# A change to a kernel

A Trainium2 kernel in Tile for eight cores. Each change is traced through the code before it is run; then its result is given, and at the end why.

## The inputs

From the reference program:

~~~python
kernel_name = 'mk_adaln_d1_jaxref_r8_cfa9b4'
~~~

The reference program's inputs, by name, type and shape, before any split over the cores:

~~~text
L0_attn_x: bfloat16 [16, 256, 128]
L0_attn_w_qkv: bfloat16 [128, 3072]
L0_attn_w_o: bfloat16 [1024, 128]
L0_attn_log_p: bfloat16 [16, 1, 1]
L0_attn_log_a: bfloat16 [16, 1, 1]
L0_attn_w1: bfloat16 [32, 32]
L0_attn_b1: bfloat16 [32]
L0_attn_w2: bfloat16 [32, 16]
L0_attn_b2: bfloat16 [16]
L0_ffn_gate_w: bfloat16 [8, 128]
L0_ffn_lb_bias: bfloat16 [8]
L0_ffn_expert_gate_w: bfloat16 [8, 64, 128]
L0_ffn_expert_up_w: bfloat16 [8, 64, 128]
L0_ffn_expert_down_w: bfloat16 [8, 128, 64]
L0_ffn_shared_gate_w: bfloat16 [128, 128]
L0_ffn_shared_up_w: bfloat16 [128, 128]
L0_ffn_shared_down_w: bfloat16 [128, 128]
L0_c: bfloat16 [16, 128]
L0_wmod: bfloat16 [128, 768]
~~~

## The kernel

This version passes the check below.

~~~python
import ml_dtypes
import numpy as np
import concourse.bass as bass
from concourse import mybir
F32 = mybir.dt.float32
BF = mybir.dt.bfloat16
HF = mybir.dt.float16
A = mybir.ActivationFunctionType
OP = mybir.AluOpType
AX = mybir.AxisListType
PSUM = bass.MemoryType.PSUM
BIG = 1e30
def input_shard_spec():
    m = ("core_a", "core_b", "hbm")
    return {"L0_attn_x": (m, None, None), "L0_c": (m, None)}
def _tables():
    d = np.arange(64)
    inv = 1.0 / 10000.0 ** (np.arange(0, 64, 2, dtype=np.float32) / 64.0)
    ang = np.arange(256, dtype=np.float32)[None, :] * inv[d % 32][:, None].astype(np.float32)
    cos, sin = np.cos(ang), np.sin(ang)
    sin = np.where((d < 32)[:, None], -sin, sin)
    cos, sin = np.tile(cos, (2, 1)), np.tile(sin, (2, 1))
    p = np.arange(128)
    m = np.arange(256)
    dist8 = np.abs(p[:, None] % 8 + 248 - m[None, :])
    future = np.where(m[None, :] - 248 > p[:, None] % 8, -BIG, 0.0)
    dist4 = np.abs(p[:, None] % 4 + 252 - np.arange(260)[None, :])
    cf = np.concatenate([dist8, future, dist4], 1).astype(np.float32)
    m2 = np.arange(259)[None, :]
    row = 4 * (p[:, None] % 4) + p[:, None] // 64
    cg = np.concatenate([np.abs(row + 242 - m2), np.where(m2 - 242 > row, -BIG, 0.0), np.abs(4 * (p[:, None] % 4) + 243 - m2)], 1).astype(np.float32)
    ident = np.eye(128)
    e8 = (p[:, None] == p[None, :] // 8) * 1.0
    e4 = (p[:, None] == p[None, :] % 64 // 4) * 1.0
    f4 = (p[:, None] == p[None, :] // 4) * 1.0
    mask8 = (p[:, None] % 8 == np.arange(8)[None, :]) * 1.0
    mask2 = np.concatenate([(p[:, None] % 4 + 4 * h == np.arange(8)[None, :]) * 1.0 for h in range(2)], 1)
    mask4 = (p[:, None] % 4 == np.arange(4)[None, :]) * 1.0
    cb = np.concatenate([ident, cos * 0.125, cos, sin * 0.125, sin, e8, e4, f4, mask8, mask2, mask4], 1)
    ex1 = (np.arange(8)[:, None] == np.arange(512)[None, :] // 64) * 1.0
    exn = np.where(np.arange(8)[:, None] == np.arange(512)[None, :] // 64, -BIG, 0.0)
    return cf, cg, cb.astype(np.float16), np.concatenate([exn, ex1], 1).astype(ml_dtypes.bfloat16)
def kernel(tc, ins, outs):
    nc = tc.nc
    x, c = ins["L0_attn_x"], ins["L0_c"]
    cf_np, cg_np, cb_np, exn_np = _tables()
    cf_d = nc.inline_tensor(cf_np, name="tab_f")
    cg_d = nc.inline_tensor(cg_np, name="tab_g")
    cb_d = nc.inline_tensor(cb_np, name="tab_b")
    exn_d = nc.inline_tensor(exn_np, name="tab_x")
    out = outs[0]
    with (
        tc.tile_pool(name="one", bufs=1) as one,
        tc.tile_pool(name="two", bufs=2) as two,
        tc.tile_pool(name="dram", bufs=1, space=bass.MemoryType.DRAM) as dram,
        tc.tile_pool(name="pS", bufs=3, space=PSUM) as pS,
        tc.tile_pool(name="pH", bufs=3, space=PSUM) as pH,
        tc.tile_pool(name="pM", bufs=2, space=PSUM) as pM,
        tc.manual_schedule(engines={mybir.EngineType.Activation, mybir.EngineType.SP}),
    ):
        def misc(dt=F32, n=512):
            return pM.tile([128, n], dt, name="misc", tag="misc")
        def hbank():
            return pH.tile([128, 512], F32, name="hb", tag="hb")
        def sbank():
            return pS.tile([128, 512], F32, name="S", tag="S")
        nc.scalar.preload_act_table_set("natural_log_exp_and_others")
        xs = one.tile([128, 2, 2, 128], BF, name="xs")
        wqkv = one.tile([128, 3072], BF, name="wqkv")
        cT = one.tile([128, 2], BF, name="cT")
        wmod = one.tile([128, 768], BF, name="wmod")
        cbt = one.tile([128, cb_np.shape[1]], HF, name="cbt")
        cft = one.tile([128, cf_np.shape[1]], F32, name="cft")
        prm = one.tile([16, 3], BF, name="prm")
        w1a = one.tile([16, 32], BF, name="w1a")
        w1b = one.tile([16, 32], BF, name="w1b")
        w2 = one.tile([32, 16], BF, name="w2")
        b1t = one.tile([128, 32], BF, name="b1t")
        b1c = one.tile([32, 1], BF, name="b1c")
        nc.sync.dma_start(out=xs[:].rearrange("p b k h -> p (b k) h"), in_=x[:, :, :].flatten_outer_dims().rearrange("(n p) h -> p n h", p=128))
        nc.scalar.dma_start(out=cT[:], in_=c[:, :].rearrange("b h -> h b"))
        nc.sync.dma_start(out=cbt[:], in_=cb_d[:, :])
        nc.scalar.dma_start(out=wqkv[:, 1024:2048], in_=ins["L0_attn_w_qkv"][:, 1024:2048])
        nc.sync.dma_start(out=wmod[:], in_=ins["L0_wmod"][:, :])
        nc.scalar.dma_start(out=wqkv[:, 0:1024], in_=ins["L0_attn_w_qkv"][:, 0:1024])
        nc.sync.dma_start(out=prm[:, 0:1], in_=ins["L0_attn_log_p"][:, 0, :])
        nc.sync.dma_start(out=prm[:, 1:2], in_=ins["L0_attn_log_a"][:, 0, :])
        nc.sync.dma_start(out=prm[:, 2:3], in_=ins["L0_attn_b2"][:].unsqueeze(1))
        nc.sync.dma_start(out=w1a[:], in_=ins["L0_attn_w1"][0:16, :])
        nc.sync.dma_start(out=w1b[:], in_=ins["L0_attn_w1"][16:32, :])
        nc.sync.dma_start(out=w2[:], in_=ins["L0_attn_w2"][:, :])
        nc.sync.dma_start(out=cft[:], in_=cf_d[:, :])
        nc.sync.dma_start(out=b1t[64:65, :], in_=ins["L0_attn_b1"][:].unsqueeze(0))
        nc.sync.dma_start(out=wqkv[:, 2048:3072], in_=ins["L0_attn_w_qkv"][:, 2048:3072])
        wo = one.tile([128, 8, 128], BF, name="wo")
        nc.sync.dma_start(out=b1c[:], in_=ins["L0_attn_b1"][:].unsqueeze(1))
        cgt = [one.tile([128, 259], F32, name=f"cg{i}", tag=f"T{15 - i}") for i in range(3)]
        for i in range(3):
            nc.sync.dma_start(out=cgt[i][:], in_=cg_d[:, 259 * i:259 * i + 259])
        nc.sync.dma_start(out=wo[:], in_=ins["L0_attn_w_o"][:, :].rearrange("(k p) h -> p k h", p=128))
        wg = one.tile([128, 5, 128], BF, name="wg")
        wu = one.tile([128, 5, 128], BF, name="wu")
        wd = one.tile([128, 8, 64], BF, name="wd")
        wds = one.tile([128, 128], BF, name="wds")
        nc.sync.dma_start(out=wg[:, 0:4, :], in_=ins["L0_ffn_expert_gate_w"][:, :, :].rearrange("(k e) i h -> (e i) k h", e=2))
        nc.sync.dma_start(out=wg[:, 4, :], in_=ins["L0_ffn_shared_gate_w"][:, :])
        nc.sync.dma_start(out=wu[:, 0:4, :], in_=ins["L0_ffn_expert_up_w"][:, :, :].rearrange("(k e) i h -> (e i) k h", e=2))
        nc.sync.dma_start(out=wu[:, 4, :], in_=ins["L0_ffn_shared_up_w"][:, :])
        nc.sync.dma_start(out=wd[:], in_=ins["L0_ffn_expert_down_w"][:, :, :].rearrange("e h i -> h e i"))
        nc.sync.dma_start(out=wds[:], in_=ins["L0_ffn_shared_down_w"][:, :])
        exn = one.tile([128, 1024], BF, name="exn")
        nc.gpsimd.memset(exn[:].bitcast(F32), 0.0)
        nc.sync.dma_start(out=exn[0:8, :], in_=exn_d[:, :])
        gw = one.tile([8, 128], BF, name="gw")
        nc.sync.dma_start(out=gw[:], in_=ins["L0_ffn_gate_w"][:, :])
        lb = one.tile([1, 8], BF, name="lb")
        nc.sync.dma_start(out=lb[:], in_=ins["L0_ffn_lb_bias"][:].unsqueeze(0))
        o = 0
        def cut(n):
            nonlocal o
            r = cbt[:, o:o + n]
            o += n
            return r
        ident, cosqh, coskh, sinq, sink = cut(128), cut(256), cut(256), cut(256), cut(256)
        e8, e4, f4, mask8, mask2, mask4 = cut(128), cut(128), cut(128), cut(8), cut(16), cut(4)
        dist8, future, dist4 = cft[:, 0:256], cft[:, 256:512], cft[:, 512:772]
        QZ = one.tile([128, 32, 4, 48], HF, name="QZ")
        QY = one.tile([128, 16, 8, 32], HF, name="QY")
        Kr = one.tile([128, 8, 2, 256], HF, name="Kr")
        Va = one.tile([128, 2, 2, 16, 65], HF, name="Va")
        NP = 3
        Pt = [one.tile([128, 2, 256], HF, name=f"Pt{i}") for i in range(NP)]
        identb = one.tile([128, 128], BF, name="identb")
        nc.vector.tensor_copy(identb[:], ident)
        eps = one.tile([128, 1], F32, name="eps")
        nc.vector.memset(eps[:], -0.5)
        def layernorm(src, dst, n, act=False):
            st = two.tile([128, n, 6], F32, name="st")
            mv = two.tile([128, n, 2], F32, name="mv")
            for i in range(n):
                nc.vector.bn_stats(st[:, i, :], src[:, i, :])
            for i in range(n):
                nc.vector.bn_aggr(mv[:, i, :], st[:, i, :])
            ve = two.tile([128, n], F32, name="ve")
            nc.vector.tensor_scalar(ve[:], mv[:, :, 1], 1e-5, None, OP.add)
            rs = two.tile([128, n], F32, name="rs")
            if act:
                nc.scalar.activation(rs[:], ve[:], A.Ln)
                nc.scalar.activation(rs[:], rs[:], A.Exp, scale=-0.5)
            else:
                nc.gpsimd.tensor_tensor(rs[:], ve[:], eps[:, 0:1].broadcast_to([128, n]), OP.pow)
            for i in range(n):
                nc.vector.tensor_scalar(dst[:, i, :], src[:, i, :], mv[:, i, 0:1], rs[:, i:i + 1], OP.subtract, OP.mult)
        ec = one.tile([128, 2], F32, name="ec")
        nc.scalar.activation(ec[:], cT[:], A.Exp, scale=-1.0)
        nc.vector.tensor_scalar(ec[:], ec[:], 1.0, None, OP.add)
        nc.vector.reciprocal(ec[:], ec[:])
        sc = one.tile([128, 2], HF, name="sc")
        nc.vector.tensor_tensor(sc[:], ec[:], cT[:], OP.mult)
        xh = one.tile([128, 4, 128], HF, name="xh")
        layernorm(xs.rearrange("p b k h -> p (b k) h"), xh, 4, True)
        for q in range(4):
            nc.gpsimd.memset(QZ[:, 8 * q:8 * q + 8].bitcast(F32), 0.0)
        nc.gpsimd.memset(Va[:, :, :, :, 64:65], 1.0)
        for t in Pt:
            nc.gpsimd.memset(t[:].bitcast(F32), 0.0)
        for q in range(2):
            nc.gpsimd.memset(QY[:, 8 * q:8 * q + 8].bitcast(F32), 0.0)
        pm = misc()
        for i, ch in enumerate((0, 1, 3, 4)):
            nc.tensor.matmul(pm[:, 2 * i:2 * i + 2], wmod[:, ch * 128:ch * 128 + 128], sc[:], start=True, stop=True)
        modT = one.tile([128, 4, 2], F32, name="modT")
        pmv = pm[:, 0:8].rearrange("p (i b) -> p i b", b=2)
        nc.vector.tensor_copy(modT[:], pmv)
        nc.vector.tensor_scalar(modT[:, 1, :], pmv[:, 1, :], 1.0, None, OP.add)
        nc.vector.tensor_scalar(modT[:, 3, :], pmv[:, 3, :], 1.0, None, OP.add)
        wsw = one.tile([128, 2048], BF, name="wsw")
        wv = wqkv[:, 0:2048].rearrange("p (c s d) -> p c s d", s=2, d=32)
        sv = wsw.rearrange("p (c s d) -> p c s d", s=2, d=32)
        for c0 in (16, 0):
            nc.vector.tensor_copy(sv[:, c0:c0 + 16, 0, :], wv[:, c0:c0 + 16, 1, :])
            nc.vector.tensor_copy(sv[:, c0:c0 + 16, 1, :], wv[:, c0:c0 + 16, 0, :])
        hT = one.tile([128, 2, 2, 128], HF, name="hT")
        px = misc(HF, 1024)
        for i in range(4):
            nc.tensor.transpose(px[:, i * 128:i * 128 + 128], xh[:, i, :], ident)
        pxv = px[:, 0:512].rearrange("p (b k t) -> p b k t", k=2, b=2)
        for b in range(2):
            nc.vector.tensor_scalar(hT[:, :, b, :], pxv[:, b, :, :], modT[:, 1, b:b + 1], modT[:, 0, b:b + 1], OP.mult, OP.add)
        KF = one.tile([128, 256], F32, name="KF")
        KT4 = one.tile([128, 260], HF, name="KT4")
        W1S = one.tile([128, 2, 32, 4], HF, name="W1S")
        W2S = one.tile([128, 2, 16, 8], HF, name="W2S")
        W1K = one.tile([128, 32, 4], HF, name="W1K")
        KG = one.tile([128, 259], F32, name="KG")
        NX = 3
        XK = [one.tile([128, 4, 2, 256], HF, name=f"XK{i}") for i in range(NX)]
        W1C = one.tile([128, 32, 4], HF, name="W1C")
        W2C = one.tile([128, 16, 4], HF, name="W2C")
        b1p = one.tile([128, 1], F32, name="b1p")
        pp2 = one.tile([128, 3], F32, name="pp2")
        npc2 = one.tile([128, 1], F32, name="npc2")
        l4b = two.tile([128, 259], F32, name="l4b", tag="t1", bufs=4)
        def tables():
            pw = misc()
            nc.tensor.matmul(pw[:, 0:32], e8[0:16, :], w1a[:], start=True, stop=True)
            nc.tensor.matmul(pw[0:64, 32:64], e4[0:16, 0:64], w1b[:], start=True, stop=True, skip_group_check=True)
            nc.tensor.matmul(pw[:, 64:80], f4[0:32, :], w2[:], start=True, stop=True, skip_group_check=True)
            for hf in range(2):
                nc.vector.tensor_tensor(
                    W1S[:, hf], pw[:, 0:32].unsqueeze(2).broadcast_to([128, 32, 4]),
                    mask8[:, 4 * hf:4 * hf + 4].unsqueeze(1).broadcast_to([128, 32, 4]), OP.mult)
                nc.vector.tensor_tensor(
                    W2S[:, hf], pw[:, 64:80].unsqueeze(2).broadcast_to([128, 16, 8]),
                    mask2[:, 8 * hf:8 * hf + 8].unsqueeze(1).broadcast_to([128, 16, 8]), OP.mult)
            nc.vector.tensor_tensor(
                W1K[0:64], pw[0:64, 32:64].unsqueeze(2).broadcast_to([64, 32, 4]),
                mask4[0:64].unsqueeze(1).broadcast_to([64, 32, 4]), OP.mult)
            pe = misc()
            nc.tensor.matmul(pe[:, 0:3], e8[0:16, :], prm[:], start=True, stop=True)
            nc.tensor.matmul(pe[0:64, 3:6], e4[0:16, 0:64], prm[:], start=True, stop=True, skip_group_check=True)
            pp = one.tile([128, 6], F32, name="pp")
            nc.vector.memset(pp[:], 0.0)
            nc.vector.tensor_copy(pp[:, 0:3], pe[:, 0:3])
            nc.vector.tensor_copy(pp[0:64, 3:6], pe[0:64, 3:6])
            nc.tensor.matmul(pe[:, 8:11], e4[0:16, :], prm[:], start=True, stop=True, skip_group_check=True)
            nc.vector.tensor_copy(pp2[:], pe[:, 8:11])
            sp = one.tile([128, 6], F32, name="sp")
            sp2 = one.tile([128, 3], F32, name="sp2")
            nc.vector.scalar_tensor_tensor(sp2[:], pp2[:], -1.0, pp2[:], OP.mult, OP.max)
            nc.scalar.activation(sp2[:], sp2[:], A.Exp, scale=-1.0)
            nc.scalar.activation(sp2[:], sp2[:], A.Ln, bias=1.0)
            nc.vector.scalar_tensor_tensor(sp2[:], pp2[:], 0.0, sp2[:], OP.max, OP.add)
            nc.vector.tensor_scalar(npc2[:], sp2[:, 0:1], -1.0, None, OP.mult)
            nc.vector.scalar_tensor_tensor(sp[:], pp[:], -1.0, pp[:], OP.mult, OP.max)
            nc.scalar.activation(sp[:], sp[:], A.Exp, scale=-1.0)
            nc.scalar.activation(sp[:], sp[:], A.Ln, bias=1.0)
            nc.vector.scalar_tensor_tensor(sp[:], pp[:], 0.0, sp[:], OP.max, OP.add)
            npc = one.tile([128, 6], F32, name="npc")
            nc.vector.tensor_scalar(npc[:], sp[:], -1.0, None, OP.mult)
            yield
            nc.scalar.activation(KF[:], dist8, A.Ln, scale=sp[:, 1:2], bias=1.0)
            nc.vector.tensor_scalar(KF[:], KF[:], npc[:, 0:1], pp[:, 2:3], OP.mult, OP.add)
            nc.vector.tensor_tensor(KF[:], KF[:], future, OP.add)
            l4 = one.tile([128, 260], F32, name="l4")
            nc.scalar.activation(l4[0:64, :], dist4[0:64, :], A.Ln, scale=sp[0:64, 4:5], bias=1.0)
            nc.gpsimd.tensor_tensor(cgt[1][:], cgt[1][:], pp2[:, 2:3].broadcast_to([128, 259]), OP.add)
            nc.scalar.activation(KG[:], cgt[0][:], A.Ln, scale=sp2[:, 1:2], bias=1.0)
            nc.scalar.activation(l4b[0:64, :], cgt[2][0:64, :], A.Ln, scale=sp2[0:64, 1:2], bias=1.0)
            nc.vector.memset(KT4[64:96, :], 1.0)
            nc.vector.tensor_scalar(KT4[0:64, :], l4[0:64, :], npc[0:64, 3:4], None, OP.mult)
            yield
            nc.scalar.activation(W1K[64:65], b1t[64:65].unsqueeze(2).broadcast_to([1, 32, 4]), A.Copy)
            yield
        def tables2():
            pw = misc()
            nc.tensor.matmul(pw[0:64, 0:32], e4[0:16, 0:64], w1b[:], start=True, stop=True, tile_position=(0, 0), skip_group_check=True)
            nc.tensor.matmul(pw[64:128, 0:32], e4[0:16, 0:64], w1a[:], start=True, stop=True, tile_position=(0, 64), skip_group_check=True)
            nc.tensor.matmul(pw[:, 64:80], f4[0:32, :], w2[:], start=True, stop=True, skip_group_check=True)
            nc.tensor.matmul(pw[:, 80:81], f4[0:32, :], b1c[:], start=True, stop=True, skip_group_check=True)
            nc.vector.tensor_tensor(
                W2C[:], pw[:, 64:80].unsqueeze(2).broadcast_to([128, 16, 4]),
                mask4.unsqueeze(1).broadcast_to([128, 16, 4]), OP.mult)
            nc.vector.tensor_tensor(
                W1C[:], pw[:, 0:32].unsqueeze(2).broadcast_to([128, 32, 4]),
                mask4.unsqueeze(1).broadcast_to([128, 32, 4]), OP.mult)
            nc.vector.tensor_copy(b1p[:], pw[:, 80:81])
            yield
            nc.vector.scalar_tensor_tensor(KG[:], KG[:], npc2[:, 0:1], cgt[1][:], OP.mult, OP.add)
            k4 = two.tile([128, 259], HF, name="k4", tag="t1", bufs=4)
            nc.vector.tensor_scalar(k4[0:64, :], l4b[0:64, :], npc2[0:64, 0:1], None, OP.mult)
            for q in range(4):
                nc.gpsimd.tensor_copy(XK[0][0:64, q], k4[0:64, 3 - q:259 - q].unsqueeze(1).broadcast_to([64, 2, 256]))
            for t in XK[1:]:
                nc.sync.dma_start(out=t[0:64], in_=XK[0][0:64])
            yield
        def warm(n=512, bank=hbank):
            nc.tensor.matmul(bank()[:, 0:n], ident, wqkv[:, 0:n], start=True, stop=True)
        def rope(blk, pair, isk, bank, pool2):
            csh = (coskh if isk else cosqh)[:, blk * 128:blk * 128 + 128]
            sn = (sink if isk else sinq)[:, blk * 128:blk * 128 + 128]
            r = two.tile([128, 2, 2, 2, 128], HF, name="r", bufs=4)
            t1 = two.tile([128, 2, 2, 128], HF, name="t1", tag="t1", bufs=4)
            t2 = two.tile([128, 2, 2, 128], HF, name="t2", bufs=3)
            for s in range(2):
                pq = bank()
                cc = (8 if isk else 0) + 2 * pair + s
                rhs = hT[:, blk].rearrange("p b t -> p (b t)")
                nc.tensor.matmul(pq[:, 0:256], wqkv[:, cc * 128:cc * 128 + 128], rhs, start=True, stop=True)
                nc.tensor.matmul(pq[:, 256:512], wsw[:, cc * 128:cc * 128 + 128], rhs, start=True, stop=True)
                nc.scalar.activation(r[:, s].rearrange("p q b t -> p (q b t)"), pq[:], A.Copy)
                yield
            nc.vector.tensor_tensor(t1[:], r[:, :, 0], csh.unsqueeze(1).unsqueeze(1).broadcast_to([128, 2, 2, 128]), OP.mult)
            e2 = nc.gpsimd if pool2 else nc.vector
            e2.tensor_tensor(t2[:], r[:, :, 1], sn.unsqueeze(1).unsqueeze(1).broadcast_to([128, 2, 2, 128]), OP.mult)
            if isk:
                nc.gpsimd.tensor_tensor(Kr[:, 2 * pair:2 * pair + 2, :, blk * 128:blk * 128 + 128], t1[:], t2[:], OP.add)
            else:
                for hh in range(2):
                    pr = slice(64 * hh, 64 * hh + 64)
                    w = 16 if blk else 8
                    if blk:
                        dst = QY[pr, :, 2 * pair:2 * pair + 2, 16 * hh:16 * hh + 16].rearrange("p n s i -> p s n i")
                    else:
                        dst = QZ[pr, :, pair, :].rearrange("p n (s c) -> p s n c", s=3)[:, 0:3:2, :, 8 * hh:8 * hh + 8]
                    nc.vector.tensor_tensor(dst, t1[pr].rearrange("p s b (g i) -> p s (b g) i", i=w),
                                            t2[pr].rearrange("p s b (g i) -> p s (b g) i", i=w), OP.add)
            yield
        def vproj(blk, eng):
            for b in range(2):
                for s in range(2):
                    pv = misc()
                    nc.tensor.matmul(pv[:], hT[:, blk, b, :], wqkv[:, 2048 + 512 * s:2560 + 512 * s], start=True, stop=True)
                    dst, src = Va[:, blk, b, 8 * s:8 * s + 8, 0:64], pv.rearrange("p (h d) -> p h d", d=64)
                    if eng == "act":
                        nc.scalar.activation(dst, src, A.Copy)
                    else:
                        nc.vector.tensor_copy(dst, src)
                    yield
        Ts, Sb, Xb, Gb, mxs = {}, {}, {}, {}, {}
        def tslot(u):
            i = u % 16
            return one.tile([128, 2, 16 * (i // 2 + 9)], F32, name=f"Tu{i}", tag=f"T{i}")
        def unit_a(g, act):
            n = 8 * (g + 1)
            S = sbank()
            with tc.high_priority(offset=100):
                for b in range(2):
                    for t in range(4):
                        for k in range(2):
                            lhsT = QZ[:, 16 * b + g, t, 16 * k:16 * k + 32]
                            nc.tensor.matmul(
                                S[32 * t:32 * t + 32, b * n:b * n + n], lhsT, Kr[:, 2 * t + k, b, 0:n],
                                start=(b == 0 and k == 0), stop=False, tile_position=(0, 32 * t), skip_group_check=True)
            X = two.tile([128, 1024], HF, name="X", bufs=2)
            if act:
                nc.scalar.activation(X[:, 0:2 * n], S[:, 0:2 * n], A.Copy)
            else:
                nc.vector.tensor_copy(X[:, 0:2 * n], S[:, 0:2 * n])
            Sb[g], Xb[g] = S, X
        def unit_b(g):
            n = 8 * (g + 1)
            X = Xb.pop(g)
            G = two.tile([128, 4, 512], HF, name="G", bufs=2)
            for hf in range(2):
                H = hbank()
                m0 = (252 if hf == 0 else 248) - 8 * g
                nc.tensor.matmul(H[:, 0:2 * n], W1K[0:65].rearrange("p c r -> p (c r)"),
                                 KT4[0:65, m0:m0 + n].unsqueeze(1).broadcast_to([65, 2, n]), start=True, stop=False)
                nc.tensor.matmul(H[:, 0:2 * n], W1S[:, hf].rearrange("p c r -> p (c r)"), X[:, 0:2 * n], start=False, stop=True)
                nc.scalar.activation(G[:, hf, 0:2 * n], H[:, 0:2 * n], A.Gelu)
            Gb[g] = G
        def unit_c(g):
            n = 8 * (g + 1)
            S, G = Sb.pop(g), Gb.pop(g)
            for hf in range(2):
                nc.tensor.matmul(S[:, 0:2 * n], W2S[:, hf].rearrange("p h r -> p (h r)"), G[:, hf, 0:2 * n],
                                 start=False, stop=hf == 1, skip_group_check=True)
            T = tslot(g)[:, :, 0:n]
            mx = one.tile([128, 2], F32, name=f"mx{g}")
            for b in range(2):
                nc.vector.tensor_tensor_reduce(
                    T[:, b, :], S[:, b * n:b * n + n], KF[:, 248 - 8 * g:248 - 8 * g + n], -1.0, 3e38, OP.add, OP.min, mx[:, b:b + 1])
            nc.vector.tensor_tensor(T, T, mx.unsqueeze(2).broadcast_to([128, 2, n]), OP.subtract)
            Ts[g] = T
        Dr = {}
        XRa = []
        def group_a(p, engines):
            n = 16 * (p + 1)
            X = two.tile([128, 1024], HF, name="X", bufs=2)[:, 0:4 * n].rearrange("p (k f) -> p k f", k=2)
            for kb in range(2):
                S = sbank()
                with tc.high_priority(offset=100):
                    for b in range(2):
                        for t in range(4):
                            nc.tensor.matmul(
                                S[32 * t:32 * t + 32, b * n:b * n + n], QY[:, 8 * b + p % 8, 4 * kb + t, :], Kr[:, 4 * kb + t, b, 0:n],
                                start=b == 0, stop=b == 1, tile_position=(0, 32 * t), skip_group_check=True)
                if engines[kb] == "act":
                    nc.scalar.activation(X[:, kb], S[:, 0:2 * n], A.Copy)
                else:
                    with tc.high_priority(offset=200):
                        nc.vector.tensor_copy(X[:, kb], S[:, 0:2 * n])
            D = Dr[p] = dram.tile([16, 16, 2, n], HF, name=f"D{p}")
            nc.sync.dma_start(out=D[:].rearrange("(k h) i b n -> (h i) k (b n)", k=2), in_=X)
        def group_r(p):
            n = 16 * (p + 1)
            D = Dr.pop(p)
            if not XRa:
                XRa.append(one.tile([128, 2, 2, 512], HF, name="XRa", tag="wsw"))
            m0 = 240 - 16 * p
            nc.sync.dma_start(out=XK[p % NX][64:128].rearrange("p q b m -> p (q b) m")[:, :, m0:m0 + n],
                              in_=D[:].rearrange("h (r q) b n -> (h r) (q b) n", q=4))
            XR = XRa[0][:, p % 2, :, 0:2 * n]
            src = D[:].rearrange("h (r z s) b n -> s (h r) z (b n)", z=2, s=2)
            for s_ in range(2):
                nc.sync.dma_start(out=XR[64 * s_:64 * s_ + 64], in_=src[s_])
        def group_u(p):
            n = 16 * (p + 1)
            XR = XRa[0][:, p % 2, :, 0:2 * n]
            for z in range(2):
                u = 2 * p + z
                T = Ts[u] = tslot(u)[:, :, 0:n]
                c0 = 242 - 16 * p - 2 * z
                nc.gpsimd.tensor_tensor(T, XR[:, z].rearrange("p (b n) -> p b n", b=2), KG[:, c0:c0 + n].unsqueeze(1).broadcast_to([128, 2, n]), OP.add)
        def group_b(p, q, heat):
            n = 16 * (p + 1)
            m0 = 240 - 16 * p
            if q == 0:
                Gb[p, 0] = two.tile([128, 4, 512], HF, name="G", bufs=2)
            H = hbank()
            if heat:
                nc.tensor.matmul(H[:, 0:heat], ident, wqkv[:, 0:heat], start=True, stop=True)
            nc.tensor.matmul(H[:, 0:2 * n], W1C.rearrange("p c r -> p (c r)"), XK[p % NX][:, q, :, m0:m0 + n], start=True, stop=True)
            nc.scalar.activation(Gb[p, 0][:, q, 0:2 * n], H[:, 0:2 * n], A.Gelu, bias=b1p[:, 0:1])
        def group_c(p, z):
            n = 16 * (p + 1)
            u = 2 * p + z
            G, T = Gb[p, 0], Ts[u]
            R = sbank()
            for s_ in range(2):
                nc.tensor.matmul(R[64 * s_:64 * s_ + 64, 0:2 * n], W2C.rearrange("p h r -> p (h r)"), G[:, 2 * z + s_, 0:2 * n],
                                 start=True, stop=True, tile_position=(0, 64 * s_), skip_group_check=True)
            mx = mxs[u] = one.tile([128, 2], F32, name=f"mx{u}")
            for b in range(2):
                nc.vector.tensor_tensor_reduce(
                    T[:, b, :], R[:, b * n:b * n + n], T[:, b, :], -1.0, 3e38, OP.add, OP.min, mx[:, b:b + 1])
        PT = [one.tile([128, 2, k + 1, 16, 128], HF, name=f"PT{k}") for k in range(2)]
        def unit_exp(u, bs=(0, 1)):
            k = u // 16
            n = 8 * (u + 1) if k == 0 else 16 * (u // 2 + 1)
            P = Pt[u % NP]
            if k == 0:
                nc.scalar.activation(P[:, :, 0:n], Ts[u], A.Exp, scale=-1.0)
            else:
                for b in bs:
                    nc.scalar.activation(P[:, b, 0:n], Ts[u][:, b, :], A.Exp, scale=-1.0, bias=mxs[u][:, b:b + 1])
            pt = hbank().bitcast(HF)[:, 0:512].rearrange("p (b j t) -> p b j t", b=2, j=2)
            for b in bs:
                for jb in range(k + 1):
                    nc.tensor.transpose(pt[:, b, jb, :], P[:, b, jb * 128:jb * 128 + 128], ident)
            if k == 0:
                ii = 8 * u
                nc.vector.tensor_copy(
                    PT[0][:, :, 0, :, ii:ii + 8], pt[:, :, 0, :].rearrange("p b (h i) -> p b h i", i=8))
            else:
                i0, z = 16 * (u // 2 - 8), u % 2
                for b in bs:
                    nc.vector.tensor_copy(
                        PT[1][:, b, :, :, i0:i0 + 16].rearrange("p j h (r z s) -> p z j s h r", z=2, s=2)[:, z],
                        pt[:, b].rearrange("p j (s h r) -> p j s h r", s=2, r=4))
        woG = one.tile([128, 2, 8, 128], HF, name="woG")
        dwG = one.tile([128, 2, 5, 128], HF, name="dwG")
        wgT = one.tile([128, 5, 128], BF, name="wgT")
        wuT = one.tile([128, 5, 128], BF, name="wuT")
        gwT = one.tile([128, 8], BF, name="gwT")
        def prep():
            pg = misc()
            for b in range(2):
                for i, ch in enumerate((2, 5)):
                    nc.tensor.matmul(pg[:, b * 256 + i * 128:b * 256 + i * 128 + 128], sc[:, b:b + 1].broadcast_to([128, 128]),
                                     wmod[:, ch * 128:ch * 128 + 128], start=True, stop=True)
            mg = two.tile([128, 512], HF, name="mg", tag="t1", bufs=4)
            sg = two.tile([128, 512], HF, name="sgn", tag="t1", bufs=4)
            gab = one.tile([128, 2, 2, 128], HF, name="gab")
            nc.scalar.activation(mg[:], pg[:], A.Abs)
            nc.vector.tensor_scalar(mg[:], mg[:], 0.25, None, OP.max)
            nc.vector.tensor_scalar(sg[:], pg[:], 0.0, 2.0, OP.is_ge, OP.mult)
            nc.vector.scalar_tensor_tensor(gab.rearrange("p b i h -> p (b i h)"), sg[:], -1.0, mg[:], OP.add, OP.mult)
            yield
            for b in range(2):
                nc.gpsimd.tensor_tensor(woG[:, b], wo[:], gab[:, b, 0].unsqueeze(1).broadcast_to([128, 8, 128]), OP.mult)
            for src, dst in ((wg, wgT), (wu, wuT)):
                pw_ = misc(BF, 1024)
                for i in range(5):
                    nc.tensor.transpose(pw_[:, i * 128:i * 128 + 128], src[:, i, :], identb[:])
                nc.scalar.activation(dst.rearrange("p k h -> p (k h)"), pw_[:, 0:640], A.Copy)
            yield
            pd = misc(BF, 1024)
            for i in range(4):
                nc.tensor.transpose(pd[:, i * 128:i * 128 + 128], wd[:, 2 * i:2 * i + 2, :].rearrange("p e i -> p (e i)"), identb[:])
            nc.tensor.transpose(pd[:, 512:640], wds[:], identb[:])
            for b in range(2):
                nc.vector.scalar_tensor_tensor(
                    dwG[:, b], pd[:, 0:640].rearrange("p (k h) -> p k h", k=5), 0.5,
                    gab[:, b, 1].unsqueeze(1).broadcast_to([128, 5, 128]), OP.mult, OP.mult)
            yield
            pgw = misc(BF, 1024)
            nc.tensor.transpose(pgw[:, 0:8], gw[:], identb[0:8, 0:8])
            nc.vector.tensor_copy(gwT[:], pgw[:, 0:8])
            yield
        x1 = one.tile([128, 2, 2, 128], F32, name="x1")
        hid = one.tile([128, 2, 5, 2, 128], HF, name="hid")
        stat = one.tile([128, 2, 2, 16], HF, name="stat")
        ones = one.tile([128, 128], HF, name="ones")
        onesb = one.tile([1, 128], BF, name="onesb")
        nc.vector.memset(onesb[:], 1.0)
        nsT0 = one.tile([128, 256], BF, name="nsT0")
        nsT1 = one.tile([128, 2, 128], BF, name="nsT1")
        nc.gpsimd.memset(nsT0[:].bitcast(F32), 0.0)
        nc.gpsimd.memset(nsT1[:].bitcast(F32), 0.0)
        x1h = one.tile([128, 2, 2, 128], HF, name="x1h")
        nc.vector.memset(ones[:], 1.0)
        def attn_out(k, bank, ev, bs=(0, 1), lag=0):
            for b in bs:
                On = two.tile([128, 16, 64], HF, name="On")
                for h0, h1 in ((0, 6), (6, 11), (11, 16)):
                    nh = h1 - h0
                    po = bank()
                    pov = po[:, 0:nh * 65].rearrange("p (h d) -> p h d", d=65)
                    for h in range(h0, h1):
                        for jb in range(k + 1):
                            nc.tensor.matmul(pov[:, h - h0, :], PT[k][:, b, jb, h, :], Va[:, jb, b, h, :], start=jb == 0, stop=jb == k)
                    ri = two.tile([128, 6], F32, name="ri")
                    nc.vector.reciprocal(ri[:, 0:nh], pov[:, :, 64])
                    nc.vector.tensor_tensor(On[:, h0:h1, :], pov[:, :, 0:64], ri[:, 0:nh].unsqueeze(2).broadcast_to([128, nh, 64]), OP.mult)
                    yield
                for _ in range(lag):
                    yield
                pot = bank().bitcast(HF)
                for i in range(8):
                    nc.tensor.transpose(pot[:, i * 128:i * 128 + 128], On[:, 2 * i:2 * i + 2, :].rearrange("p h d -> p (h d)"), ident)
                OT = two.tile([128, 8, 128], HF, name="OT")
                if ev == "act":
                    nc.scalar.activation(OT.rearrange("p k t -> p (k t)"), pot[:], A.Copy)
                elif ev == "dve":
                    nc.vector.tensor_copy(OT.rearrange("p k t -> p (k t)"), pot[:])
                else:
                    nc.vector.tensor_copy(OT[:, 0:4].rearrange("p k t -> p (k t)"), pot[:, 0:512])
                    nc.scalar.activation(OT[:, 4:8].rearrange("p k t -> p (k t)"), pot[:, 512:1024], A.Copy)
                yield
                for _ in range(lag):
                    yield
                pa = bank()
                for i in range(8):
                    nc.tensor.matmul(pa[:, 0:128], OT[:, i, :], woG[:, b, i, :], start=i == 0, stop=i == 7)
                nc.vector.tensor_tensor(x1[:, k, b, :], pa[:, 0:128], xs[:, b, k, :], OP.add)
                nc.gpsimd.tensor_copy(x1h[:, k, b, :], x1[:, k, b, :])
                yield
        def ffn(k, bank):
            xh2 = two.tile([128, 2, 128], HF, name="xh2")
            layernorm(x1[:, k], xh2, 2)
            for _ in range(7):
                yield
            h2 = two.tile([128, 2, 128], HF, name="h2")
            pl = bank()
            for b in range(2):
                nc.tensor.matmul(pl[:, 8 * b:8 * b + 8], onesb[:], lb[:], start=b == 0, stop=False, skip_group_check=True)
            ph = bank().bitcast(HF)
            for b in range(2):
                nc.tensor.transpose(ph[:, b * 128:b * 128 + 128], xh2[:, b, :], ident)
                nc.vector.tensor_scalar(h2[:, b, :], ph[:, b * 128:b * 128 + 128], modT[:, 3, b:b + 1], modT[:, 2, b:b + 1], OP.mult, OP.add)
                nc.tensor.matmul(pl[:, 8 * b:8 * b + 8], h2[:, b, :], gwT[:], start=False, stop=b == 1, skip_group_check=True)
            yield
            yield
            sg = two.tile([128, 2, 8], F32, name="sg")
            nc.scalar.activation(sg[:], pl[:, 0:16].rearrange("p (b e) -> p b e", b=2), A.Tanh, scale=0.5)
            nc.vector.tensor_scalar(sg[:], sg[:], 1.0, 0.5, OP.add, OP.mult)
            m8 = two.tile([128, 2, 8], F32, name="m8")
            rp = two.tile([128, 2, 8], F32, name="rp")
            for b in range(2):
                nc.vector.max(m8[:, b, :], sg[:, b, :])
            dn = two.tile([128, 2], F32, name="dn")
            nc.vector.scalar_tensor_tensor(dn[:], m8[:, :, 0], 1e-8, m8[:, :, 1], OP.add, OP.add)
            nc.vector.memset(m8[:, :, 2:8], -1.0)
            for b in range(2):
                nc.vector.match_replace(rp[:, b, :], m8[:, b, :], sg[:, b, :], -1.0)
            nsel = two.tile([128, 2, 8], BF, name="nsel")
            nc.vector.tensor_scalar(nsel[:], rp[:], 0.0, None, OP.is_ge)
            for _ in range(6):
                yield
            pn = bank().bitcast(BF)
            for b in range(2):
                nc.tensor.transpose(pn[0:8, b * 128:b * 128 + 128], nsel[:, b, :], identb[:])
            nc.vector.tensor_copy(nsT0[0:8, :], pn[0:8, 0:256])
            nc.vector.tensor_scalar(stat[:, k, :, 8:16], rp[:], 0.0, None, OP.is_lt)
            nc.vector.reciprocal(dn[:], dn[:])
            for b in range(2):
                nc.vector.scalar_tensor_tensor(stat[:, k, b, 0:8], sg[:, b, :], dn[:, b:b + 1], stat[:, k, b, 8:16], OP.mult, OP.mult)
            yield
            yield
            h2f = h2.rearrange("p b t -> p (b t)")
            def gate_up(ck):
                pg = bank()
                gt = pg[:, 0:256]
                masked = ck < 4
                nc.tensor.matmul(gt, wgT[:, ck, :], h2f, start=True, stop=not masked, skip_group_check=True)
                if masked:
                    nc.tensor.matmul(gt, exn[:, ck * 128:ck * 128 + 128], nsT0[:], start=False, stop=True, skip_group_check=True)
                nc.tensor.matmul(pg[:, 256:512], wuT[:, ck, :], h2f, start=not masked, stop=True, skip_group_check=True)
                return pg
            prev = None
            for ck in range(6):
                cur = gate_up(ck) if ck < 5 else None
                if prev is not None:
                    th = two.tile([128, 256], F32, name="th")
                    nc.scalar.activation(th[:], prev[:, 0:256], A.Tanh, scale=0.5)
                    nc.vector.scalar_tensor_tensor(th[:], th[:], 1.0, prev[:, 0:256], OP.add, OP.mult)
                    nc.vector.tensor_tensor(hid[:, k, ck - 1].rearrange("p b t -> p (b t)"), th[:], prev[:, 256:512], OP.mult)
                prev = cur
                yield
        def ffn_late(b, bank, mid=None):
            k = 1
            xh2 = two.tile([128, 1, 128], HF, name="xl")
            layernorm(x1[:, k, b:b + 1], xh2, 1)
            yield
            h2 = two.tile([128, 128], HF, name="hl")
            pl = bank()
            nc.tensor.matmul(pl[:, 0:8], onesb[:], lb[:], start=True, stop=False, skip_group_check=True)
            ph = bank().bitcast(HF)
            nc.tensor.transpose(ph[:, 0:128], xh2[:, 0, :], ident)
            nc.vector.tensor_scalar(h2[:], ph[:, 0:128], modT[:, 3, b:b + 1], modT[:, 2, b:b + 1], OP.mult, OP.add)
            nc.tensor.matmul(pl[:, 0:8], h2[:], gwT[:], start=False, stop=True, skip_group_check=True)
            yield
            sg = two.tile([128, 8], F32, name="sl")
            nc.scalar.activation(sg[:], pl[:, 0:8], A.Tanh, scale=0.5)
            groups = ((0, 1), (2, 3), (4,))
            pgs = []
            def gate_up(cks):
                pg = bank()
                m = len(cks)
                for j, ck in enumerate(cks):
                    nc.tensor.matmul(pg[:, j * 128:j * 128 + 128], wgT[:, ck, :], h2[:], start=j == 0, stop=False, skip_group_check=True)
                for j, ck in enumerate(cks):
                    nc.tensor.matmul(pg[:, (m + j) * 128:(m + j) * 128 + 128], wuT[:, ck, :], h2[:], start=False, stop=j == m - 1, skip_group_check=True)
                return pg
            nc.vector.tensor_scalar(sg[:], sg[:], 1.0, 0.5, OP.add, OP.mult)
            m8 = two.tile([128, 8], F32, name="ml")
            rp = two.tile([128, 8], F32, name="rl")
            nc.vector.max(m8[:], sg[:])
            dn = two.tile([128, 1], F32, name="dl")
            nc.vector.scalar_tensor_tensor(dn[:], m8[:, 0:1], 1e-8, m8[:, 1:2], OP.add, OP.add)
            nc.vector.memset(m8[:, 2:8], -1.0)
            nc.vector.match_replace(rp[:], m8[:], sg[:], -1.0)
            sel = two.tile([128, 8], BF, name="el")
            nc.vector.tensor_scalar(sel[:], rp[:], 0.0, None, OP.is_lt)
            nc.vector.tensor_scalar(stat[:, k, b, 8:16], rp[:], 0.0, None, OP.is_lt)
            nc.vector.reciprocal(dn[:], dn[:])
            nc.vector.scalar_tensor_tensor(stat[:, k, b, 0:8], sg[:], dn[:], sel[:], OP.mult, OP.mult)
            pgs = [gate_up(groups[0])]
            pn = bank().bitcast(BF)
            nc.tensor.transpose(pn[0:8, 0:128], sel[:], identb[:])
            nsT = nsT1[:, b]
            nc.vector.tensor_copy(nsT[0:8, :], pn[0:8, 0:128])
            yield
            if mid:
                mid()
            hm = one.tile([128, 4, 128], HF, name=f"hm{b}")
            for gi, cks in enumerate(groups):
                pg = pgs[gi]
                m = len(cks)
                w = m * 128
                if gi < 2:
                    pgs.append(gate_up(groups[gi + 1]))
                th = two.tile([128, 256], F32, name="th")
                u = two.tile([128, 256], HF, name="u")
                v = two.tile([128, 256], HF, name="v")
                nc.scalar.activation(th[:, 0:w], pg[:, 0:w], A.Tanh, scale=0.5)
                nc.scalar.activation(u[:, 0:w], pg[:, w:2 * w], A.Copy)
                nc.vector.scalar_tensor_tensor(v[:, 0:w], th[:, 0:w], 1.0, pg[:, 0:w], OP.add, OP.mult)
                dst = hm[:, 2 * gi:2 * gi + 2, :].rearrange("p k t -> p (k t)") if gi < 2 else hid[:, k, 4, b, :]
                nc.vector.tensor_tensor(dst, v[:, 0:w], u[:, 0:w], OP.mult)
                yield
            mk = two.tile([128, 4, 128], HF, name="mk")
            pk = bank()
            for j in range(4):
                nc.tensor.matmul(pk[:, j * 128:j * 128 + 128], exn[:, 512 + j * 128:640 + j * 128], nsT, start=j == 0, stop=j == 3, skip_group_check=True)
            nc.scalar.activation(mk.rearrange("p k t -> p (k t)"), pk[:], A.Copy)
            nc.vector.tensor_tensor(hid[:, k, 0:4, b, :], hm[:], mk[:], OP.mult)
            yield
        def run(g):
            for _ in g:
                pass
        def chain(*gens):
            for g in gens:
                yield from g
        def step(g, n=1):
            for _ in range(n):
                next(g, None)
        def group_loop(p0, p1, side, engines, heat):
            for p in range(p0, p1):
                group_u(p)
                group_b(p, 0, heat)
                step(side)
                group_b(p, 1, heat)
                if p + 3 < p1:
                    group_a(p + 3, engines)
                if p + 2 < p1:
                    group_r(p + 2)
                step(side)
                group_b(p, 2, heat)
                if p > p0:
                    group_c(p - 1, 0)
                    group_c(p - 1, 1)
                step(side)
                group_b(p, 3, heat)
                step(side)
            group_c(p1 - 1, 0)
            group_c(p1 - 1, 1)
        def mlp_phase(gs, side, per, act):
            gs = list(gs)
            unit_a(gs[0], act)
            for i, g in enumerate(gs):
                if i + 1 < len(gs):
                    unit_a(gs[i + 1], act)
                unit_b(g)
                if i:
                    unit_c(gs[i - 1])
                step(side, per)
            unit_c(gs[-1])
            run(side)
        cyc = [0]
        def anybank():
            cyc[0] += 1
            return (sbank, hbank, misc)[cyc[0] % 3]()
        tb = tables()
        step(tb)
        for i in range(4):
            run(rope(0, i, True, anybank, i > 0))
            warm()
            run(rope(0, i, False, anybank, False))
            warm()
            if i == 2:
                step(tb)
        run(tb)
        for _ in range(6):
            warm()
        side = chain(*[rope(1, i, isk, misc, isk) for i in range(4) for isk in (True, False)], vproj(0, "act"), prep())
        rs_ = side
        side = chain((next(rs_) for _ in range(9)), tables2(), rs_)
        mlp_phase(range(0, 16), side, 2, False)
        side = vproj(1, "act")
        for g in range(0, 16):
            if g in (4, 7, 11):
                group_a({4: 8, 7: 9, 11: 10}[g], ("act", "dve"))
            if g in (8, 12):
                group_r(8 + (g == 12))
            unit_exp(g)
            step(side, 1)
        run(side)
        side = chain(attn_out(0, misc, "dve", (0, 1), 1), ffn(0, misc))
        with tc.manual_schedule(engines={mybir.EngineType.PE}):
            group_loop(8, 16, side, ("act", "dve"), 0)
        for g in range(16, 32):
            unit_exp(g, (0,))
            if g > 20:
                step(side)
        run(side)
        side = attn_out(1, anybank, "dve", (0,))
        for g in range(16, 32):
            unit_exp(g, (1,))
            if g % 3 == 0:
                step(side)
        run(side)
        mine = one.tile([128, 8], F32, name="mine")
        every = one.tile([128, 8, 8], F32, name="every")
        def exchange():
            pst = anybank()
            for i in range(4):
                nc.tensor.matmul(pst[:, 0:16], ones[:], stat[:, i // 2, i % 2, :], start=i == 0, stop=i == 3)
            psv = pst[:, 0:16].rearrange("p (f e) -> p f e", e=2)
            for e in range(2):
                nc.vector.tensor_copy(mine[64 * e:64 * e + 64, :], psv[64 * e:64 * e + 64, :, e])
            with tc.collective(replica_groups=[list(range(8))], shared_outs=[every[:]], sems=1) as cc:
                (sem,) = cc.sems
                inc = cc.remote_dma_broadcast_einops(every[:], mine[:], remote_sem=sem, repeat="R p f -> S p R f")
                cc.wait_inc(sem, inc, acquire=[every[:]])
        at, f0, f1 = attn_out(1, anybank, "both", (1,)), ffn_late(0, anybank), ffn_late(1, anybank, exchange)
        for it in (f0, at, at, f0, at, at, f0, at, f1, f0, f0, f1, f0, f1, f0):
            step(it)
        run(f0)
        run(f1)
        tot = one.tile([128, 2, 4], F32, name="tot")
        nc.vector.tensor_reduce(tot.rearrange("p s c -> p (s c)"), every[:].rearrange("p r f -> p f r"), axis=AX.X, op=OP.add)
        cnt = one.tile([128, 4], F32, name="cnt")
        nc.vector.tensor_scalar(cnt[:], tot[:, 1, :], 1.0, None, OP.max)
        nc.vector.reciprocal(cnt[:], cnt[:])
        wm = one.tile([128, 4], F32, name="wm")
        nc.vector.tensor_tensor(wm[:], cnt[:], tot[:, 0, :], OP.mult)
        dwS = one.tile([128, 2, 4, 128], HF, name="dwS")
        for ck in range(4):
            if ck % 2:
                nc.scalar.activation(dwS[:, :, ck, :], dwG[:, :, ck, :], A.Copy, scale=wm[:, ck:ck + 1])
            else:
                nc.vector.tensor_scalar(dwS[:, :, ck, :], dwG[:, :, ck, :], wm[:, ck:ck + 1], None, OP.mult)
        fin = one.tile([128, 2, 256], BF, name="fin")
        fulls = one.tile([128, 2, 8, 256], BF, name="fulls", tag="QY")
        full = [fulls[:, b] for b in range(2)]
        for b in range(2):
            pf = anybank()
            for par in range(2):
                for k in range(2):
                    dst = pf[64 * k:64 * k + 64, par * 128:par * 128 + 128]
                    nc.tensor.matmul(dst, ident[:, par::2], x1h[:, k, b, :], start=par == 0, stop=False, tile_position=(0, 64 * k), skip_group_check=True)
            for ck in (4, 0, 1, 2, 3):
                for par in range(2):
                    for k in range(2):
                        dst = pf[64 * k:64 * k + 64, par * 128:par * 128 + 128]
                        rhs = dwS[:, b, ck, :] if ck < 4 else dwG[:, b, 4, :]
                        nc.tensor.matmul(dst, hid[:, k, ck, b, par::2], rhs, start=False, stop=ck == 3 and par == 1, tile_position=(0, 64 * k), skip_group_check=True)
            if b:
                nc.scalar.activation(fin[:, b, :], pf[:, 0:256], A.Copy)
            else:
                nc.vector.tensor_copy(fin[:, b, :], pf[:, 0:256])
        with tc.collective(replica_groups=[list(range(8))], shared_outs=[fulls[:]], sems=2) as cc:
            incs = [cc.remote_dma_broadcast_einops(full[b], fin[:, b, :], remote_sem=cc.sems[b], repeat="R p f -> S p R f") for b in range(2)]
            for b in range(2):
                cc.wait_inc(cc.sems[b], incs[b], acquire=[full[b]])
        ov = out[:, :, :].rearrange("(r b) (p t) h -> b p r (t h)", b=2, t=2)
        for b in range(2):
            nc.sync.dma_start(out=ov[b], in_=full[b])
~~~

## The check

Each version is built for the chip and then run in the instruction-level simulator with its race detector on. The run must end, and the outputs must be finite and agree with the reference within bounds. A version can fail by a data race, a semaphore race, a deadlock, NaN or inf, wrong values, a read of memory that it has not written, or a refusal by the build. The simulator fills memory that was never written with NaN and refuses most reads of bytes that still belong to an earlier tile. Tile gives a tile its slot at its first write; tiles of one tag take their slots in the order in which the code first writes them, while other ready work may be reordered; a deadlock over slots is found when the kernel is built.

## Change 1, to the kernel above

~~~diff
--- before.py
+++ after.py
@@ -258,17 +258,21 @@
             nc.tensor.matmul(pw[64:128, 0:32], e4[0:16, 0:64], w1a[:], start=True, stop=True, tile_position=(0, 64), skip_group_check=True)
             nc.tensor.matmul(pw[:, 64:80], f4[0:32, :], w2[:], start=True, stop=True, skip_group_check=True)
             nc.tensor.matmul(pw[:, 80:81], f4[0:32, :], b1c[:], start=True, stop=True, skip_group_check=True)
-            nc.vector.tensor_tensor(
-                W2C[:], pw[:, 64:80].unsqueeze(2).broadcast_to([128, 16, 4]),
+            pws = two.tile([128, 96], F32, name="pws", tag="t1", bufs=4)
+            nc.scalar.activation(pws[:, 0:81], pw[:, 0:81], A.Copy)
+            nc.gpsimd.tensor_tensor(
+                W1C[:], pws[:, 0:32].unsqueeze(2).broadcast_to([128, 32, 4]),
+                mask4.unsqueeze(1).broadcast_to([128, 32, 4]), OP.mult)
+            nc.gpsimd.tensor_tensor(
+                W2C[:], pws[:, 64:80].unsqueeze(2).broadcast_to([128, 16, 4]),
                 mask4.unsqueeze(1).broadcast_to([128, 16, 4]), OP.mult)
-            nc.vector.tensor_tensor(
-                W1C[:], pw[:, 0:32].unsqueeze(2).broadcast_to([128, 32, 4]),
-                mask4.unsqueeze(1).broadcast_to([128, 32, 4]), OP.mult)
-            nc.vector.tensor_copy(b1p[:], pw[:, 80:81])
-            yield
-            nc.vector.scalar_tensor_tensor(KG[:], KG[:], npc2[:, 0:1], cgt[1][:], OP.mult, OP.add)
+            nc.gpsimd.tensor_copy(b1p[:], pws[:, 80:81])
+            yield
+            nc.scalar.activation(KG[:], KG[:], A.Copy, scale=npc2[:, 0:1])
+            nc.gpsimd.tensor_tensor(KG[:], KG[:], cgt[1][:], OP.add)
             k4 = two.tile([128, 259], HF, name="k4", tag="t1", bufs=4)
-            nc.vector.tensor_scalar(k4[0:64, :], l4b[0:64, :], npc2[0:64, 0:1], None, OP.mult)
+            nc.scalar.activation(k4[0:64, :], l4b[0:64, :], A.Copy, scale=npc2[0:64, 0:1])
+            yield
             for q in range(4):
                 nc.gpsimd.tensor_copy(XK[0][0:64, q], k4[0:64, 3 - q:259 - q].unsqueeze(1).broadcast_to([64, 2, 256]))
             for t in XK[1:]:
@@ -361,7 +365,7 @@
             for b in range(2):
                 nc.vector.tensor_tensor_reduce(
                     T[:, b, :], S[:, b * n:b * n + n], KF[:, 248 - 8 * g:248 - 8 * g + n], -1.0, 3e38, OP.add, OP.min, mx[:, b:b + 1])
-            nc.vector.tensor_tensor(T, T, mx.unsqueeze(2).broadcast_to([128, 2, n]), OP.subtract)
+            nc.gpsimd.tensor_tensor(T, T, mx.unsqueeze(2).broadcast_to([128, 2, n]), OP.subtract)
             Ts[g] = T
         Dr = {}
         XRa = []
@@ -435,7 +439,10 @@
             else:
                 for b in bs:
                     nc.scalar.activation(P[:, b, 0:n], Ts[u][:, b, :], A.Exp, scale=-1.0, bias=mxs[u][:, b:b + 1])
-            pt = hbank().bitcast(HF)[:, 0:512].rearrange("p (b j t) -> p b j t", b=2, j=2)
+            pb = hbank()
+            pt = pb.bitcast(HF)[:, 0:512].rearrange("p (b j t) -> p b j t", b=2, j=2)
+            if 6 <= u < 16:
+                nc.tensor.matmul(pb[:, 256:512], ident, wqkv[:, 0:256], start=True, stop=True)
             for b in bs:
                 for jb in range(k + 1):
                     nc.tensor.transpose(pt[:, b, jb, :], P[:, b, jb * 128:jb * 128 + 128], ident)
@@ -540,7 +547,7 @@
         def ffn(k, bank):
             xh2 = two.tile([128, 2, 128], HF, name="xh2")
             layernorm(x1[:, k], xh2, 2)
-            for _ in range(7):
+            for _ in range(6):
                 yield
             h2 = two.tile([128, 2, 128], HF, name="h2")
             pl = bank()
@@ -567,7 +574,7 @@
                 nc.vector.match_replace(rp[:, b, :], m8[:, b, :], sg[:, b, :], -1.0)
             nsel = two.tile([128, 2, 8], BF, name="nsel")
             nc.vector.tensor_scalar(nsel[:], rp[:], 0.0, None, OP.is_ge)
-            for _ in range(6):
+            for _ in range(5):
                 yield
             pn = bank().bitcast(BF)
             for b in range(2):
@@ -681,7 +688,7 @@
             for p in range(p0, p1):
                 group_u(p)
                 group_b(p, 0, heat)
-                step(side)
+                step(side, 2 if p < p0 + 3 else 1)
                 group_b(p, 1, heat)
                 if p + 3 < p1:
                     group_a(p + 3, engines)
@@ -706,7 +713,7 @@
                 unit_b(g)
                 if i:
                     unit_c(gs[i - 1])
-                step(side, per)
+                step(side, per(g))
             unit_c(gs[-1])
             run(side)
         cyc = [0]
@@ -725,11 +732,11 @@
         run(tb)
         for _ in range(6):
             warm()
-        side = chain(*[rope(1, i, isk, misc, isk) for i in range(4) for isk in (True, False)], vproj(0, "act"), prep())
+        side = chain(*[rope(1, i, isk, misc, isk) for i in range(4) for isk in (True, False)], vproj(0, "dve"), prep())
         rs_ = side
         side = chain((next(rs_) for _ in range(9)), tables2(), rs_)
-        mlp_phase(range(0, 16), side, 2, False)
-        side = vproj(1, "act")
+        mlp_phase(range(0, 16), side, lambda g: 3 if g < 4 else 2, False)
+        side = vproj(1, "dve")
         for g in range(0, 16):
             if g in (4, 7, 11):
                 group_a({4: 8, 7: 9, 11: 10}[g], ("act", "dve"))
~~~

### Trace

1. The diff, hunk by hunk.
 - `tables2`: new tile `pws` [128, 96] F32, tag `t1`, filled on ScalarE from `pw[:, 0:81]` (PSUM, tag `misc`). `W1C`, `W2C` and `b1p` now come from `pws` on GpSimd. `KG` becomes a ScalarE scale plus a GpSimd add, `k4` a ScalarE copy. One more `yield`.
 - `unit_c`: the subtract on `T` moves from VectorE to GpSimd.
 - `unit_exp`: the bank gets the name `pb`, and for u 6..15 a filler matmul writes `pb[:, 256:512]`.
 - `ffn`: waiting yields 7 to 6 and 6 to 5.
 - `group_loop`: two side steps instead of one for the first three p.
 - `mlp_phase`: `per` becomes a function, 3 for g < 4 and 2 after.
 - Both `vproj` calls evacuate on VectorE.

2. `tables2`, operand legality. `pw` is PSUM, and GpSimd cannot access PSUM, as the Trainium skill's PSUM page states. The new GpSimd operands are `pws`, `mask4`, `W1C`, `W2C`, `b1p`, `KG` and `cgt[1]`, all SBUF. F32 with HF inputs on GpSimd already occurs in `group_u` (`XR` HF, `KG` F32). ScalarE `A.Copy` with a per-partition `scale` already occurs for `dwS`. Placement is legal.

3. `tables2`, which bytes of `pw` exist? `pw = misc()` is a fresh [128, 512] F32 tile, one bank. Its writers, in order:
 - `pw[0:64, 0:32]`, from `w1b`;
 - `pw[64:128, 0:32]`, from `w1a`;
 - `pw[:, 64:80]`, from `w2`;
 - `pw[:, 80:81]`, from `b1c`.
 
 The written columns are therefore 0..31 on all 128 partitions and 64..80 on all 128. Columns 32..63 have no writer in `tables2`. (In `tables()` a different `pw` does write `pw[0:64, 32:64]`, but that is another `misc()` tile.)

4. What does the new code read? `nc.scalar.activation(pws[:, 0:81], pw[:, 0:81], A.Copy)` reads columns 0..80 contiguously, so columns 32..63 (bytes 128..255 of the bank) on all partitions are included. The removed code read only `pw[:, 64:80]`, `pw[:, 0:32]` and `pw[:, 80:81]`, which matches the written set exactly.

5. Could something else have filled columns 32..63 under this tile? `start=True` clears has_written bits over the bank and leaves unaddressed data alone: the PSUM page says only bits are cleared, and bytes the matmul does not write keep their old data. No memset touches `pw`. The `misc` tag has two banks. Before `tables2`, three ropes of block 1 took six `misc` tiles, and each wrote `pq[:, 0:256]` and `pq[:, 256:512]`. Columns 32..63 thus hold rope results of an earlier tile of the tag. The check refuses most reads of bytes that still belong to an earlier tile; had the bank been untouched, the bytes would be NaN and never written. Both cases fall in the same class.

6. Does it matter that `pws[:, 32:64]` is never consumed? `W1C` takes `pws[:, 0:32]`, `W2C` takes 64:80, `b1p` takes 80:81. The garbage would never reach an output, so values would be unharmed on a chip. The refusal, however, is at the read itself, on the ScalarE instruction, and later disuse does not remove it.

7. Is that line reached? `side = chain((next(rs_) for _ in range(9)), tables2(), rs_)`. With 3 steps per unit, g = 0, 1, 2 consume the nine rope steps, and the first step at g = 3 enters `tables2`. It is unconditional and straight-line.

8. Tag `t1` (4 slots). Live around `tables2`: `l4b` from `tables()` until the `k4` copy; `pws` until its three GpSimd readers finish; then `k4`. The rope `t1` tiles before them are consumed by adds that depend only on earlier work. At most three long holders share four slots, and every holder's release precedes the later request in code order. No cycle appears.

9. `KG` and `cgt[1]`. `cgt[1]` lives in tag `T14`, whose next owner is written in `unit_c(14)`. The GpSimd add is traced at g = 3, and Tile orders the release behind it. `KG` is scaled in place, then added: the same arithmetic as before.

10. `k4` and the added yield. `k4[0:64, :]` is written over all 259 columns before the yield; the slices `3 - q:259 - q` span 0..258. All are written.

11. `unit_c`: `T` and `mx` are SBUF, so GpSimd may take them, and `unit_exp` reads `Ts[u]` under a tracked dependency.

12. `unit_exp` filler. `pt` covers 512 HF, bytes 0..1023; `pb[:, 256:512]` F32 covers bytes 1024..2047. They are disjoint, and transposes do not accumulate, so the cleared bits do no harm. `wqkv` is bufs=1 with a tag of its own, and `ident` × `wqkv` is the operand pair `warm` uses.

13. Step counts. The side chain yields 24 + 3 + 4 + 4 = 35; `mlp_phase` gives 12 + 24 = 36, and `run(side)` drains any rest. The `ffn` yields and extra `group_loop` steps only shift trace positions, with data order kept by dependencies. `per` is now called as `per(g)` and its only caller passes a lambda. `vproj` on VectorE takes the existing `else` branch.

14. Weighing. One fault stands: the ScalarE copy of `pw[:, 0:81]` covers 32 columns that this tile never wrote and that belong to earlier rope tiles. It occurs on every schedule, early in the MLP phase, before any value could differ. No build-rule breach, race or slot cycle turned up ahead of it. The forecast is a refused read of unwritten or stale PSUM.

Verdict before the run: it reads memory that it has not written, or goes out of bounds (chance of passing: 4 in 100).

### Result

The version read memory that it had not written, or went out of bounds.

~~~text
concourse.bass_interp.WorkerFailure: Worker process crashed during simulation: 1 (exit code 1), 2 (exit code 1), 3 (exit code 1), 4 (exit code 1), 5 (exit code 1), 6 (exit code 1), 7 (exit code 1), 8 (exit code 1)
Worker 1 raised RuntimeError: Attempt to read data for psum tensor misc_651 (id: 54) accessed memory that's potentially conflicting with
- misc_605 (line 62, id: 49)
~~~

## Trying a fix

Steps 3 to 5 found this fault. The reader's tile misc_651 is likely `pw` of `tables2`; misc_605, whose line 62 is the `misc` helper, is likely an earlier tile still owning columns 32..63. The copy must read only the written ranges, 0..31 and 64..80.

~~~diff
--- before.py
+++ after.py
@@ -260,5 +260,6 @@
             nc.tensor.matmul(pw[:, 80:81], f4[0:32, :], b1c[:], start=True, stop=True, skip_group_check=True)
             pws = two.tile([128, 96], F32, name="pws", tag="t1", bufs=4)
-            nc.scalar.activation(pws[:, 0:81], pw[:, 0:81], A.Copy)
+            nc.scalar.activation(pws[:, 0:32], pw[:, 0:32], A.Copy)
+            nc.scalar.activation(pws[:, 64:81], pw[:, 64:81], A.Copy)
             nc.gpsimd.tensor_tensor(
                 W1C[:], pws[:, 0:32].unsqueeze(2).broadcast_to([128, 32, 4]),
~~~

Both copies now read only bytes that the four matmuls of `tables2` write, and together they fill everything that `W1C`, `W2C` and `b1p` take from `pws`. The extra ScalarE instruction adds no tile, bank or slot. What remains is a fault hidden behind the early stop, such as the filler matmul sharing a bank with the transposes or the changed side steps; the tile order gives no sign of either. Chance of passing: 88 in 100.

The patched version passed the check.

The pass confirms that reading columns 0..31 and 64..80 closes the refused read; that the two tiles are `pw` of `tables2` and an earlier owner of its bank stays likely, as the try says. The patch cures the fault and gives up only the single copy, for one more ScalarE instruction. Another place to mend, not run here, is the columns of the matmuls: with `w2` written to 32:48 and `b1c` to 48:49, one copy of 0:49 would have no gap. The other hunks passed together, and none was tested alone; the patched version was not run on a chip.

## Why change 1 failed

The check's text gives the rule: most reads of bytes that still belong to an earlier tile are refused; this one was, although no later instruction uses columns 32..63. Before the change, the three VectorE reads took only 0:32, 64:80 and 80:81, each inside columns that this tile's matmuls had written. On a chip the stale columns would land in `pws[:, 32:64]`, which nothing reads, so by the code only the checker objects.

The trace in hindsight. Steps 3 to 5 decided it, and they hold: written columns against columns read, and who held the bank before.

By the code, the last tiles in both `misc` banks before `pw` are rope tiles. The message does not name the writer, but its ids 49 and 54 fit the first tile of the third rope and `pw`: between them the code takes the rope's second tile, the `S` of `unit_a(4)` and the two `H` of `unit_b(3)`.

Step 8's "every holder's release precedes the later request in code order" does not hold for `l4b` and `k4`: the copy that last reads `l4b` is also the first write of `k4`, so both hold a slot at once. The four slots have room for that.

The result settles the doubt of step 5 between never-written and stale bytes: stale. The patched version built and ran to the end with its three holders in `t1`, as step 8 expected.

To carry over. When several narrow reads of a tile are merged into one contiguous copy, compare the copied columns with the columns that this tile's own writers fill; a gap can hold another tile's bytes, whose read the check refuses even if no later code uses them, or bytes that were never written.
